# Redistributing the message-weight tiles over the three phases by strip parity, with new buffer placement, transposition grouping and back-loading

A Trainium2 kernel in raw Bass, reviewed for correctness before it was run.

## The reference

~~~python
import numpy as np
import jax
import jax.numpy as jnp
def _softmax(x, axis=-1):
    return jax.nn.softmax(x, axis=axis)
def _gelu(x):
    return jax.nn.gelu(x, approximate=True)
def _silu(x):
    return jax.nn.silu(x)
def _sigmoid(x):
    return jax.nn.sigmoid(x)
def _layernorm(x, axis=-1, eps=1e-05):
    m = jnp.mean(x, axis=axis, keepdims=True)
    v = jnp.var(x, axis=axis, keepdims=True)
    return (x - m) / jnp.sqrt(v + eps)
def _scatter_add(tgt, idx, src, axis=0):
    return tgt.at[idx].add(src)
def _segment_sum(src, seg, n):
    return jax.ops.segment_sum(src, seg, n)
kernel_name = 'mk_adj_preln_d2_adj_r2_2fbaab'
def setup_inputs(seed: int=0):
    np.random.seed(seed)
    _w = jnp.asarray
    def _rec_inputs():
        import jax
        import jax.numpy as jnp
        _gk = jax.random.key(seed)
        x = -0.0005207 + 1.001 * jax.random.normal(jax.random.fold_in(_gk, 1), (4096, 128), jnp.float32)
        _a = jax.random.bernoulli(jax.random.fold_in(_gk, 2), 0.00390625, (4096, 4096))
        _a = jnp.logical_or(_a, jnp.swapaxes(_a, -1, -2))
        _a = jnp.logical_or(_a, jnp.eye(4096, dtype=bool))
        _af = _a.astype(jnp.float32)
        _af = _af * jax.random.uniform(jax.random.fold_in(_gk, 3), (4096, 4096), jnp.float32, 0.05, 5.41998)
        adj = _af
        return (x, adj)
    x, adj = _rec_inputs()
    def _L0_gnn_setup():
        import jax, jax.numpy as jnp
        import numpy as np
        N = 4096
        C = 128
        key = jax.random.key(seed)
        k1, k2, k3 = jax.random.split(key, 3)
        x = jax.random.normal(k1, (N, C), dtype=jnp.float32)
        evals = jax.random.uniform(k2, (N,), dtype=jnp.float32)
        evecs = jax.random.normal(k3, (N, N), dtype=jnp.float32)
        t = jnp.ones((1,), dtype=jnp.float32)
        return {'x': x, 'evals': evals, 'evecs': evecs, 't': t}
    _L0_gnn_all = _L0_gnn_setup()
    _L0_gnn_in = {k: v for k, v in _L0_gnn_all.items() if k in ('evals', 't')}
    del _L0_gnn_all
    def _L1_gnn_setup():
        import jax, jax.numpy as jnp
        import numpy as np
        N = 4096
        D = 128
        CUTOFF = 1.0
        MU = 1.0
        SIGMA = 0.5
        def sensitivity(r, mu, sigma):
            return jnp.exp(-(1.0 / r - 1.0 / mu) ** 2 / (2.0 * sigma * sigma))
        key = jax.random.key(seed)
        k_z, k_d, k_w = jax.random.split(key, 3)
        z = jax.random.normal(k_z, (N, D), dtype=jnp.float32)
        dist_matrix = jax.random.uniform(k_d, (N, N), dtype=jnp.float32) * 2.0 + 0.05
        W = jax.random.normal(k_w, (D, D), dtype=jnp.float32)
        B = jnp.zeros((D,), dtype=jnp.float32)
        return {'z': z, 'dist_matrix': dist_matrix, 'W': W, 'B': B}
    _L1_gnn_all = _L1_gnn_setup()
    _L1_gnn_in = {k: v for k, v in _L1_gnn_all.items() if k in ('W', 'B')}
    del _L1_gnn_all
    return {'x': x, 'adj': adj, 'L0_gnn_evals': _L0_gnn_in['evals'], 'L0_gnn_t': _L0_gnn_in['t'], 'L1_gnn_W': _L1_gnn_in['W'], 'L1_gnn_B': _L1_gnn_in['B']}
def reference(x, adj, L0_gnn_evals, L0_gnn_t, L1_gnn_W, L1_gnn_B):
    import jax
    import jax.numpy as jnp
    def _L0_gnn_ref(x, evals, evecs, t):
        import jax, jax.numpy as jnp
        import numpy as np
        N = 4096
        C = 128
        t_eff = jnp.clip(t[0], 1e-08, None)
        x_spec = jnp.einsum('nk,nc->kc', evecs, x)
        coefs = jnp.exp(-evals * t_eff)[:, None]
        out = jnp.einsum('nk,kc->nc', evecs, coefs * x_spec)
        return out
    def _L1_gnn_ref(z, dist_matrix, W, B):
        import jax, jax.numpy as jnp
        import numpy as np
        N = 4096
        D = 128
        CUTOFF = 1.0
        MU = 1.0
        SIGMA = 0.5
        def sensitivity(r, mu, sigma):
            return jnp.exp(-(1.0 / r - 1.0 / mu) ** 2 / (2.0 * sigma * sigma))
        msg = z @ W + B
        sens = sensitivity(dist_matrix, MU, SIGMA)
        weights = jnp.where(dist_matrix < CUTOFF, sens, 0.0)
        return weights @ msg
    h = jnp.maximum(_layernorm(x, axis=-1), 0.0)
    x = x + _L0_gnn_ref(h, L0_gnn_evals, adj, L0_gnn_t)
    h = jnp.maximum(_layernorm(x, axis=-1), 0.0)
    x = x + _L1_gnn_ref(h, adj, L1_gnn_W, L1_gnn_B)
    return x
_drawn_inputs = setup_inputs
def setup_inputs(seed=0):
    import zlib
    import numpy as np
    out = dict(_drawn_inputs(seed))
    spreads = {'L1_gnn_B': (0.0, 0.8)}
    factors = {'L1_gnn_W': 8.0}
    for name, (base, spread) in spreads.items():
        noise = np.random.default_rng([zlib.crc32(name.encode()), seed]).standard_normal(out[name].shape)
        drawn = base * np.exp(spread * noise) if base else spread * noise
        out[name] = jnp.asarray(drawn.astype(out[name].dtype))
    for name, factor in factors.items():
        out[name] = (out[name] * factor).astype(out[name].dtype)
    return out
~~~

## The kernel before

This version passed the check below.

Parts that the change does not touch are left out, as marked.

~~~python
import concourse.bass as bass
from concourse import mybir
from contextlib import ExitStack
def adjacency_diffusion_message_kernel(nc: bass.Bass, x_in: bass.AP, adj: bass.AP, evals: bass.AP, t_in: bass.AP,
                                       w_in: bass.AP, b_in: bass.AP, out: bass.AP):
    fp32 = mybir.dt.float32
    ALU = mybir.AluOpType
    ACT = mybir.ActivationFunctionType
    P = 128
    N, C = x_in.shape
    BLOCKS = 4
    ROWS = BLOCKS * P
    TILES = 8
    COLS = TILES * P
    CHUNKS = N // ROWS
    STRIPS = N // COLS
    UNITS = CHUNKS * STRIPS
    BODY = 8
    BODIES = UNITS // BODY
    SPECTRUM, DIFFUSE, MESSAGE, DRAIN = range(4)
    N_W = {SPECTRUM: 3, DIFFUSE: 2, MESSAGE: 3}
    FIRST_W = {DIFFUSE: 0, SPECTRUM: 2, MESSAGE: 5}
    STORED = FIRST_W[MESSAGE]
    GROUPS = TILES // 2
    QUADS = 4
    B32 = 32
    R_BLOCKS = ROWS // B32
    RING = 4
    LOADS = UNITS // RING
    MSG_LAG = 4
    AHEAD = 3
    EPS = 1e-5
    T_MIN = 1e-8
    R_TINY = float(2.0 ** -30)
    SIGN_OFF = 0x7FFFFFFF
    assert FIRST_W[SPECTRUM] == N_W[DIFFUSE] == 2 and TILES * B32 * QUADS == COLS
    assert STORED == N_W[SPECTRUM] + N_W[DIFFUSE] and STORED + N_W[MESSAGE] == TILES
    TURNED = N_W[SPECTRUM]
    adj_full = adj.rearrange("(n b p) (k c) -> n k p b c", b=BLOCKS, p=P, c=COLS)
    adj_quads = adj.rearrange("(n r i) (k q c) -> n k q i r c", r=R_BLOCKS, i=B32, q=QUADS, c=COLS // QUADS)
    ev_quads = evals.rearrange("(k q t j) -> k t q j", q=QUADS, t=TILES, j=B32)
    x_chunks = x_in.rearrange("(n b p) c -> n p b c", b=BLOCKS, p=P)
    out_chunks = out.rearrange("(n b p) c -> n p b c", b=BLOCKS, p=P)
    w_dram = nc.dram_tensor("weights_t", [CHUNKS, STRIPS, P, STORED, ROWS], fp32).ap()
    ctx = ExitStack()
    with ctx:
        def sb(name, shape):
            return ctx.enter_context(nc.sbuf_tensor(name, shape, fp32))
        def sem(name):
            return ctx.enter_context(nc.semaphore(name))
        unit = sb("unit", [P, RING, BLOCKS * COLS])
        unit_full = unit[:, :, :].rearrange("p r (b c) -> p r b c", b=BLOCKS)
        unit_quads = unit[:, :, :].rearrange("p r (b c) -> p r b c", b=R_BLOCKS)
        MSG_COLS = 4 * B32
        BACK = STORED - 1
        E_PART = R_BLOCKS * MSG_COLS
        unit_msg = unit[:, :, 0:E_PART].rearrange("p r (b c) -> p r b c", b=R_BLOCKS)
        w_back = unit[:, :, E_PART:E_PART + BACK * ROWS].rearrange("p r (t n) -> p r t n", t=BACK)
        x = sb("x", [P, CHUNKS, BLOCKS, C])
        h = sb("h", [P, CHUNKS, BLOCKS, C])
        msg = h[:, :, :, :].rearrange("p n b c -> p (n b) c")
        adj_t = sb("adj_t", [P, 2, TILES, ROWS])
        work = sb("work", [P, 32 * ROWS])
        s = work[:, 0:STRIPS * TILES * C].rearrange("p (t c) -> p t c", c=C)
        STAGE_AT = (8, 11)
        MAG_AT = {SPECTRUM: (None, None, 14, 17), DIFFUSE: (20, 24, 26, 30), MESSAGE: (8, 11, 0, 20)}
        WEIGHT_AT = {SPECTRUM: (20, 23, 26, 29), DIFFUSE: (22, 14, 17, 28), MESSAGE: (3, 24, 14, 17)}
        def work_tiles(at, n):
            return work[:, at * ROWS:(at + n) * ROWS]
        def mag(phase, slot):
            if phase == SPECTRUM and slot < 2:
                return adj_t[:, 1, 3 * slot:3 * slot + N_W[SPECTRUM], :].rearrange("p t n -> p (t n)")
            return work_tiles(MAG_AT[phase][slot], N_W[phase])
        def weight(phase, slot):
            return work_tiles(WEIGHT_AT[phase][slot], N_W[phase])
        def stage(slot):
            return work_tiles(STAGE_AT[slot], N_W[SPECTRUM])
        spec_t = sb("spec_t", [P, TILES, P])
        acc_t = sb("acc_t", [P, ROWS])
        h2 = sb("h2", [P, BLOCKS, C])
        h2_t = sb("h2_t", [P, TILES, P])
        ident = sb("ident", [P, P])
        w_sb = sb("w_sb", [C, C])
# ... lines 84 to 96 left out
        ps = ctx.enter_context(nc.psum_tensor("ps", [P, 8, 512], fp32))
        x_here = [sem(f"x_here{c}") for c in range(CHUNKS)]
        small_here = sem("small_here")
        ident_ready = sem("ident_ready")
# ... lines 101 to 106 left out
        spectrum_used = sem("spectrum_used")
        turned = sem("turned")
        copied = sem("copied")
        diffuse_turned = sem("diffuse_turned")
# ... lines 111 to 152 left out
        def count(phase, b, j):
            return phase * UNITS + BODY * b + j
        def late(phase, first, j, lag):
            return phase - 1 if first and j < lag else phase
        def tails(phase, b, first, j):
            found = [(phase, 2 * b, j - 4)] if phase != DRAIN else []
            if not first:
                found += [(phase, 2 * (b - 1), j + 4), (phase, 2 * (b - 1) + 1, j)]
            elif phase > 0:
                found += [(phase - 1, CHUNKS - 2, j + 4), (phase - 1, CHUNKS - 1, j)]
            return [f for f in found if f[0] in (DIFFUSE, MESSAGE) and f[2] >= 1]
        def ended_strip(phase, b, first):
            if phase == SPECTRUM and not first:
                return b - 1
            if phase == DIFFUSE and first:
                return STRIPS - 1
            return None
        def w_tiles(phase):
            return slice(0, N_W[phase])
        def from_adj(ph):
            return adj_t[:, :, w_tiles(ph), :].rearrange("p s t n -> p s (t n)")
        unit_tiles = unit[:, :, :].rearrange("p r (bq t j) -> p r t bq j", t=TILES, j=B32)
        def strip_of(phase, b, first, j, step):
            return b - 1 if not first else BODIES - 1
        def parity(j, step):
            return 1 if step == j else 0
        def tail_bank(phase, chunk_parity):
            return chunk_parity + (2 if phase == DIFFUSE else 0)
        def w_back_last(slot):
            return adj_t[:, 0, TILES - RING + slot, :]
        def turn_bank(jj, t):
            return 4 + (TURNED * jj + t) % 4
        block = ctx.enter_context(nc.Block())
        @block.sync
        def _(sp):
            def load_weights(bb, jj):
                sp.wait_ge(x_here[0], 16)
                sp.wait_ge(w_stored[jj % RING], 16 * (LOADS + BODY // RING * bb + jj // RING + 1))
                if isinstance(bb, int) and bb == 0 and jj == 0:
                    for i in range(RING):
                        sp.wait_ge(w_stored[i], 16 * LOADS)
                if not (isinstance(bb, int) and bb == 0 and jj < RING):
                    sp.wait_ge(message_done, BODY * bb + jj - RING + 1)
                elif jj == 0:
                    sp.wait_ge(diffuse_done, GROUPS * (UNITS - 1))
                src = w_dram[2 * bb + jj // STRIPS, jj % STRIPS]
                sp.dma_start(w_back[:, jj % RING], src[:, 0:BACK, :]).then_inc(w_here[jj % RING], 16)
                sp.dma_start(w_back_last(jj % RING), src[:, BACK, :]).then_inc(w_here[jj % RING], 16)
            def period(phase, b, first, j):
                g = count(phase, b, j)
                u = BODY * b + j
                slot = j % RING
                if late(phase, first, j, 7) == SPECTRUM:
                    f = FIRST_W[SPECTRUM]
                    jj = (j - 7) % BODY
                    bb = b if j >= 7 else (BODIES - 1 if first else b - 1)
                    sp.wait_ge(copied, TURNED * (BODY * bb + jj + 1))
                    sp.dma_start(w_dram[jj, bb][:, f:f + N_W[SPECTRUM], :],
                                 stage(jj % 2).rearrange("p (t n) -> p t n", n=ROWS)).then_inc(w_stored[jj % RING], 16)
                if late(phase, first, j, 7) == DIFFUSE:
                    jj = (j - 7) % BODY
                    bb = b if j >= 7 else (BODIES - 1 if first else b - 1)
                    f = FIRST_W[DIFFUSE]
                    sp.wait_ge(weight_done, count(DIFFUSE, bb, jj) + 1)
                    sp.dma_start(w_dram[2 * bb + jj // STRIPS, jj % STRIPS][:, f:f + N_W[DIFFUSE], :],
                                 weight(DIFFUSE, jj % RING).rearrange("p (t n) -> p t n", n=ROWS))\
                        .then_inc(w_stored[jj % RING], 16)
                if phase != DRAIN:
                    old = late(phase, first, j, RING)
                    if old == SPECTRUM:
                        sp.wait_ge(spectrum_used, g - RING + 1)
                        sp.wait_ge(z_done, g - RING + 1)
                    elif old == DIFFUSE:
                        sp.wait_ge(diffuse_turned, GROUPS * (g - RING - UNITS) + GROUPS)
                    elif old == MESSAGE:
                        sp.wait_ge(message_turned, u - RING + 1)
                    if phase == SPECTRUM:
                        sp.dma_start(unit_full[:, slot], adj_full[j, b]).then_inc(unit_here[slot], 16)
                    else:
                        for q in range(QUADS):
                            src = adj_quads[2 * b + j // STRIPS, j % STRIPS, q]
                            dst = unit_quads if phase == DIFFUSE else unit_msg
                            if phase == MESSAGE:
                                src = src[:, :, TILES * B32 - MSG_COLS:TILES * B32]
                            sp.dma_start(dst[q * B32:(q + 1) * B32, slot], src).then_inc(unit_here[slot], 16)
                if phase == MESSAGE and first and j < RING:
                    load_weights(0, j)
                if late(phase, first, j, 4) == MESSAGE and not (phase == MESSAGE and first and j < 2 * RING):
                    load_weights(b if j >= 4 else (BODIES - 1 if first else b - 1), (j - 4) % BODY)
            sp.dma_start(x[:, 0], x_chunks[0]).then_inc(x_here[0], 16)
            for i in range(BLOCKS - 1):
                sp.dma_start(unit_full[:, 0, i], adj_full[0, 0][:, i]).then_inc(first_here[i], 16)
            sp.dma_start(unit_full[:, 0, BLOCKS - 1], adj_full[0, 0][:, BLOCKS - 1]).then_inc(unit_here[0], 16)
            sp.dma_start(x[:, 1], x_chunks[1]).then_inc(x_here[1], 16)
            for j in range(1, BODY):
                period(SPECTRUM, 0, True, j)
                if j + 1 < CHUNKS:
                    sp.dma_start(x[:, j + 1], x_chunks[j + 1]).then_inc(x_here[j + 1], 16)
            with sp.Fori(1, BODIES) as b:
                for j in range(BODY):
                    period(SPECTRUM, b, False, j)
            bodies(sp, DIFFUSE, period)
            bodies(sp, MESSAGE, period)
            bodies(sp, DRAIN, period, 4)
        @block.gpsimd
        def _(pool):
# ... lines 259 to 265 left out
        def _(act):
            def copy_unit(phase, b, first, j):
                if late(phase, first, j, 4) != SPECTRUM:
                    return
                jj = (j - 4) % BODY
                bb = b if j >= 4 else (BODIES - 1 if first else b - 1)
                if not (phase == SPECTRUM and first and j < 6):
                    act.wait_ge(w_stored[(jj - 2) % RING], 16 * (BODY // RING * bb + (jj - 2) // RING + 1))
                for t in range(TURNED):
                    act.wait_ge(turned, TURNED * (BODY * bb + jj) + t + 1)
                    nc.scalar.activation(stage(jj % 2)[:, t * ROWS:(t + 1) * ROWS], ps[:, turn_bank(jj, t), :],
                                         ACT.Copy).then_inc(copied, 1)
            def mag_unit(phase, b, first, j):
                u = BODY * b + j
                act.wait_ge(diffuse_turned, GROUPS * u + 1)
                if first and j < RING:
                    act.wait_ge(turned, TURNED * (UNITS - RING + j + 1))
                else:
                    act.wait_ge(weight_done, UNITS + u - RING + 1)
                nc.scalar.activation(mag(DIFFUSE, j % RING), from_adj(DIFFUSE)[:, j % 2],
                                     ACT.Abs).then_inc(abs_done, 1)
            def ln_unit(phase, b, first, j):
                ph = late(phase, first, j, 1)
                if ph not in (SPECTRUM, DIFFUSE, MESSAGE):
                    return
                g = count(phase, b, j) - 1
                slot = (j - 1) % RING
                if ph == SPECTRUM:
                    act.wait_ge(mag_done, g + 1)
                elif ph == DIFFUSE:
                    act.wait_ge(abs_done, g - UNITS + 1)
                else:
                    act.wait_ge(mag_done, g - UNITS + 1)
                old = late(phase, first, j, 1 + RING)
                bb = b if j >= 1 + RING else (b - 1 if not first else BODIES - 1)
                loads = BODY // RING * bb + ((j - 1 - RING) % BODY) // RING + 1
                if ph == old == SPECTRUM:
                    act.wait_ge(turned, TURNED * (g - RING + 1))
                elif ph == old == DIFFUSE:
                    act.wait_ge(w_stored[slot], 16 * (LOADS + loads))
                elif old == SPECTRUM:
                    if slot in (0, 3):
                        act.wait_ge(turned, TURNED * (UNITS - 2 if slot == 0 else UNITS))
                    else:
                        act.wait_ge(weight_done, UNITS - 2 + slot)
                elif old == DIFFUSE and slot == 0:
                    act.wait_ge(diffuse_done, GROUPS * UNITS)
                elif old == DIFFUSE and slot == 1:
                    act.wait_ge(weight_done, 2 * UNITS - 1)
                elif old == DIFFUSE:
                    act.wait_ge(w_stored[slot - 1], 16 * 2 * LOADS)
                elif old == MESSAGE:
                    act.wait_ge(message_done, g - RING - MESSAGE * UNITS + 1)
                nc.scalar.activation(weight(ph, slot), mag(ph, slot), ACT.Ln,
                                     bias=tiny_sb[:, :]).then_inc(ln_done, 1)
            def square_unit(phase, b, first, j):
                ph = late(phase, first, j, 2)
# ... lines 323 to 326 left out
                act.wait_ge(z_done, g + 1)
                nc.scalar.activation(weight(ph, slot), mag(ph, slot), ACT.Square).then_inc(sq_done, 1)
            def inv_unit(phase, b, first, j):
                ph = late(phase, first, j, 1)
# ... lines 331 to 334 left out
                act.wait_ge(ln_done, g + 1)
                nc.scalar.activation(weight(ph, slot), weight(ph, slot), ACT.Exp,
                                     scale=-1.0).then_inc(inv_done, 1)
            def exp_unit(phase, b, first, j):
# ... lines 339 to 343 left out
                act.wait_ge(sq_done, g + 1)
                nc.scalar.activation(weight(ph, slot), weight(ph, slot), ACT.Exp,
                                     scale=-2.0).then_inc(exp_done, 1)
            def rstd_start(n, par):
# ... lines 348 to 354 left out
            def period(phase, b, first, j):
                if phase == SPECTRUM and first and j + 1 < CHUNKS:
                    rstd_start(j + 1, (j + 1) % 2)
                strip = ended_strip(phase, b, first)
# ... lines 359 to 363 left out
                for ph, chunk, step in tails(phase, b, first, j):
                    n = chunk + (CHUNKS if ph == MESSAGE else 0)
                    if (ph, step) in ((DIFFUSE, 1), (MESSAGE, 4)):
                        par = parity(j, step)
                        if ph == DIFFUSE:
                            act.wait_ge(diffuse_done, GROUPS * STRIPS * (chunk + 1))
                        else:
                            act.wait_ge(message_done, STRIPS * (chunk + 1))
                        act.wait_ge(acc_turned, n)
                        nc.scalar.activation(acc_t[:, :], ps[:, par, :], ACT.Copy).then_inc(acc_copied, 1)
                    if (ph, step) == (DIFFUSE, 4):
                        par = parity(j, step)
                        act.wait_ge(h2_turned, chunk + 1)
                        nc.scalar.activation(
                            h2_t[:, :, :].rearrange("p t (a q j) -> p a q t j", a=2, q=2)[:, par],
                            ps[:, tail_bank(ph, par), :].rearrange("p (q t j) -> p q t j", q=2, t=TILES), ACT.Relu).then_inc(h2t_ready, 1)
                    if (ph, step) == (MESSAGE, 6):
                        act.wait_ge(out_ready, chunk + 1)
# ... lines 382 to 389 left out
                for ph, chunk, step in tails(phase, b, first, j):
                    if (ph, step) == (DIFFUSE, 2):
                        rstd_start(CHUNKS + chunk, parity(j, step))
                if phase == SPECTRUM and first and j == 5:
                    act.wait_ge(ev_transposed, 1)
# ... lines 395 to 399 left out
            rstd_start(0, 0)
            for k in range(STRIPS):
                act.dma_start(ev_rows[k * TILES:(k + 1) * TILES, :].rearrange("t (q j) -> t q j", q=QUADS),
                              ev_quads[k]).then_inc(small_here, 16)
            act.dma_start(t_sb[:, :], t_in.partition_broadcast(P)).then_inc(small_here, 16)
# ... lines 405 to 409 left out
            bodies(act, DRAIN, period, 7)
            act.wait_ge(out_stored, 16 * CHUNKS)
        @block.vector
        def _(dve):
            def diffuse_turn(b, first, j, q):
                u = BODY * b + j
                if q == 0:
                    dve.wait_ge(unit_here[j % RING],
                                16 * (LOADS + QUADS * (BODY // RING * b + j // RING + 1)))
                if not (first and j < 2):
                    dve.wait_ge(diffuse_done, GROUPS * (u - 2) + q + 1)
                if q == 0 and first and j == 1:
                    dve.wait_ge(weight_done, UNITS - 2)
                if q == 0 and not (first and j < 2):
                    dve.wait_ge(z_done, UNITS + u - 1)
                src = unit_quads[:, j % RING, :, 2 * q * B32:(2 * q + 2) * B32].rearrange("p r (t i) -> p t r i", t=2)
                dst = adj_t[:, j % 2, 2 * q:2 * q + 2, :].rearrange("p t (r i) -> p t r i", i=B32)
                nc.vector.transpose(dst, src).then_inc(diffuse_turned, 1)
            def message_turn(b, first, j):
                dve.wait_ge(unit_here[j % RING],
                            16 * (LOADS + QUADS * (LOADS + BODY // RING * b + j // RING + 1)))
                if first and j < 2:
                    dve.wait_ge(diffuse_done, GROUPS * (UNITS - 1 + j))
                dve.wait_ge(z_done, 2 * UNITS + BODY * b + j - 1)
                nc.vector.transpose(
                    adj_t[:, j % 2, w_tiles(MESSAGE), :].rearrange("p t (r i) -> p t r i", i=B32),
                    unit_msg[:, j % RING, :, MSG_COLS - N_W[MESSAGE] * B32:MSG_COLS]
                    .rearrange("p r (t i) -> p t r i", i=B32)).then_inc(message_turned, 1)
            def mag_unit(phase, b, first, j):
                u = BODY * b + j
                dst = mag(phase, j % RING)
                if not (phase == SPECTRUM and first and j < RING):
                    dve.wait_ge(weight_done, count(phase, b, j) - RING + 1)
                if phase == SPECTRUM:
                    if first and j == 0:
                        for i in range(BLOCKS - 1):
                            dve.wait_ge(first_here[i], 16)
                    dve.wait_ge(unit_here[j % RING], 16 * (BODY // RING * b + j // RING + 1))
                    dst = dst.rearrange("p (t bq j) -> p t bq j", t=N_W[SPECTRUM], j=B32)
                    src = unit_tiles[:, j % RING, FIRST_W[SPECTRUM]:FIRST_W[MESSAGE]]
                else:
                    dve.wait_ge(message_turned, u + 1)
                    if first and j < 2:
                        for i in range(RING):
                            dve.wait_ge(w_stored[i], 16 * LOADS)
                    if first and j == 2:
                        dve.wait_ge(diffuse_done, GROUPS * UNITS)
                    if first and j == 3:
                        dve.wait_ge(w_stored[0], 16 * 2 * LOADS)
                    src = from_adj(phase)[:, j % 2]
                nc.vector.tensor_scalar(dst.bitcast(mybir.dt.int32), src.bitcast(mybir.dt.int32), SIGN_OFF, None,
                                        ALU.bitwise_and).then_inc(mag_done, 1)
            def z_unit(phase, b, first, j):
                ph = late(phase, first, j, 1)
                if ph not in (SPECTRUM, DIFFUSE, MESSAGE):
                    return
                g, slot = count(phase, b, j) - 1, (j - 1) % RING
                dve.wait_ge(inv_done, g + 1)
                if ph == SPECTRUM:
                    rows = [(unit_tiles[:, slot, FIRST_W[SPECTRUM] + t],
                             *(buf(ph, slot)[:, t * ROWS:(t + 1) * ROWS].rearrange("p (bq j) -> p bq j", j=B32)
                               for buf in (mag, weight))) for t in range(N_W[SPECTRUM])]
                else:
                    rows = [(from_adj(ph)[:, (j - 1) % 2], mag(ph, slot), weight(ph, slot))]
                for r, z, inv in rows:
                    last = nc.vector.scalar_tensor_tensor(out=z, in0=r, scalar=1.0, in1=inv, op0=ALU.subtract,
                                                          op1=ALU.mult)
                last.then_inc(z_done, 1)
            def mask_unit(phase, b, first, j):
                ph = late(phase, first, j, 3)
# ... lines 480 to 482 left out
                dve.wait_ge(exp_done, g + 1)
                nc.vector.scalar_tensor_tensor(out=weight(ph, slot), in0=mag(ph, slot), scalar=0.0,
                                               in1=weight(ph, slot), op0=ALU.is_lt,
                                               op1=ALU.mult).then_inc(weight_done, 1)
            def ln_stats(n, par, rows):
                nc.vector.memset(newton[:, par, 1:2], 0.0)
                for i in range(BLOCKS):
                    last = nc.vector.bn_stats(bn[:, par, i], rows[:, i])
                last.then_inc(bn_done, 1)
                dve.wait_ge(bn_done, n + 1)
# ... lines 493 to 495 left out
                last.then_inc(mv_done, 1)
            def ln_apply(n, par, rows, centred):
                dve.wait_ge(rstd0_done, n + 1)
                nc.vector.tensor_tensor(newton[:, par], rstd0[:, par], rstd0[:, par], ALU.mult).then_inc(nr1_done, 1)
# ... lines 500 to 508 left out
                for i in range(BLOCKS):
                    last = nc.vector.tensor_scalar(centred[:, i], rows[:, i], mv[:, par, i, 0:1],
                                                   rstd[:, par, i:i + 1], ALU.subtract, ALU.mult)
                last.then_inc(centred_done, 1)
# ... lines 513 to 515 left out
            def ln_x_apply(c):
                ln_apply(c, c % 2, x[:, c], h[:, c])
                dve.wait_ge(centred_done, c + 1)
                nc.vector.tensor_scalar(h[:, c], h[:, c], 0.0, None, ALU.max).then_inc(h_ready, 1)
            def period(phase, b, first, j):
                strip = ended_strip(phase, b, first)
# ... lines 522 to 529 left out
                for ph, chunk, step in tails(phase, b, first, j):
# ... lines 531 to 547 left out
                    if (ph, step) == (MESSAGE, 5):
                        dve.wait_ge(acc_turned, CHUNKS + chunk + 1)
                        nc.vector.tensor_tensor(x[:, chunk], x[:, chunk], bank, ALU.add).then_inc(out_ready, 1)
                if phase == DIFFUSE:
# ... lines 552 to 568 left out
                if phase == SPECTRUM and first and j == 4:
                    dve.wait_ge(small_here, 16 * (STRIPS + 3))
                    nc.vector.tensor_scalar(t_neg[:, :], t_sb[:, :], T_MIN, -1.0, ALU.max, ALU.mult)\
                        .then_inc(t_ready, 1)
# ... lines 573 to 580 left out
        def _(pe):
            def turn_unit(phase, b, first, j):
# ... lines 583 to 585 left out
                bb = b if j >= 4 else (BODIES - 1 if first else b - 1)
                pe.wait_ge(weight_done, BODY * bb + jj + 1)
                for t in range(TURNED):
                    n = TURNED * (BODY * bb + jj) + t
                    if not (isinstance(n, int) and n < 4):
                        pe.wait_ge(copied, n - 3)
                    for i in range(BLOCKS):
                        at = t * ROWS + i * P
                        last = nc.tensor.transpose(ps[:, turn_bank(jj, t), i * P:(i + 1) * P],
                                                   weight(SPECTRUM, jj % RING)[:, at:at + P], ident[:, :])
                    last.then_inc(turned, 1)
            def spectrum_period(phase, b, first, j):
                if first and j == 4:
                    pe.wait_ge(ident_ready, 2)
                if first and j == 5:
                    pe.wait_ge(small_here, 16 * (STRIPS + 3))
                    nc.tensor.transpose(ps[:, 2, 0:N // P], ev_rows[:, :], ident[0:N // P, 0:N // P])\
                        .then_inc(ev_transposed, 1)
                if not first or j > 0:
                    pe.wait_ge(unit_here[j % RING], 16 * (BODY // RING * b + j // RING + 1))
                turn_unit(phase, b, first, j)
                if first:
                    pe.wait_ge(h_ready, j + 1)
                elif j == 0:
                    pe.wait_ge(spec_copied, b)
                for i in range(BLOCKS):
                    if first and j == 0:
                        pe.wait_ge(first_here[i] if i < BLOCKS - 1 else unit_here[0], 16)
                    for half in range(2):
                        last = nc.tensor.matmul(ps[:, half, :], h[:, j, i, :],
# ... lines 616 to 619 left out
            def strip_tail(phase, b, first, j):
                strip = ended_strip(phase, b, first)
                if strip is None or j != 1:
                    return
                pe.wait_ge(spec_copied, strip + 1)
                pe.wait_ge(coef_ready, 1)
                for t in range(TILES):
                    last = nc.tensor.transpose(ps[:, 2 + t // 4, (t % 4) * P:(t % 4 + 1) * P],
                                               spec_t[:, t, :], ident[:, :])
                last.then_inc(spec_turned, 1)
            def diffuse_sum(b, first, j, q):
                u = BODY * b + j
                strip = j % STRIPS
                acc = j // STRIPS
                pe.wait_ge(diffuse_turned, GROUPS * u + q + 1)
                if q == 0 and first and j == 0:
                    pe.wait_ge(spec_copied, STRIPS)
                if q == 0 and first and j < STRIPS:
                    pe.wait_ge(s_ready, strip + 1)
                if q == 0 and strip == 0 and not first:
                    pe.wait_ge(acc_copied, 2 * b + acc - 1)
                for t in range(2):
                    tile = 2 * q + t
                    last = nc.tensor.matmul(ps[:, acc, :], s[:, strip * TILES + tile, :], adj_t[:, j % 2, tile, :],
                                            start=(strip == 0 and tile == 0),
                                            stop=(strip == STRIPS - 1 and tile == TILES - 1))
                last.then_inc(diffuse_done, 1)
            def turn_acc(ph, chunk, bank):
                n = chunk + (CHUNKS if ph == MESSAGE else 0)
                pe.wait_ge(acc_copied, n + 1)
                for i in range(BLOCKS):
                    last = nc.tensor.transpose(ps[:, bank, i * P:(i + 1) * P], acc_t[:, i * P:(i + 1) * P],
                                               ident[:, :])
                last.then_inc(acc_turned, 1)
            def chunk_tails(phase, b, first, j):
                for ph, chunk, step in tails(phase, b, first, j):
                    par = parity(j, step)
                    bank = tail_bank(ph, par)
                    if (ph, step) == (DIFFUSE, 1):
                        if first and ph == phase:
                            pe.wait_ge(s_ready, STRIPS)
                        turn_acc(ph, chunk, bank)
                    if (ph, step) == (DIFFUSE, 3):
                        pe.wait_ge(centred_done, CHUNKS + chunk + 1)
                        for i in range(BLOCKS):
                            last = nc.tensor.transpose(ps[:, bank, i * P:(i + 1) * P], h2[:, i], ident[:, :])
                        last.then_inc(h2_turned, 1)
                    if (ph, step, par) == (DIFFUSE, 4, 1):
                        k = strip_of(phase, b, first, j, step)
                        pe.wait_ge(h2t_ready, chunk + 1)
                        if ph == phase and first:
                            pe.wait_ge(copied, TURNED * UNITS)
                        for t in range(TILES):
                            last = nc.tensor.matmul(ps[:, 4 + t // 4, (t % 4) * P:(t % 4 + 1) * P],
                                                    h2_t[:, t, :],
# ... lines 675 to 678 left out
            def diffuse_period(phase, b, first, j):
                turn_unit(phase, b, first, j)
                for q in range(GROUPS):
                    diffuse_sum(b, first, j, q)
                    if q == 1:
                        strip_tail(phase, b, first, j)
                        chunk_tails(phase, b, first, j)
            def stored_sum(bb, jj):
                strip, acc, slot = jj % STRIPS, jj // STRIPS, jj % RING
                start = isinstance(bb, int) and bb == 0
                if strip == 0:
                    pe.wait_ge(acc_copied, CHUNKS - 1 if start and acc == 0 else CHUNKS)
                if start and acc == 0:
                    pe.wait_ge(msg_ready, strip + 1)
                pe.wait_ge(w_here[slot], 32 * (BODY // RING * bb + jj // RING + 1))
                for t in range(STORED):
                    nc.tensor.matmul(ps[:, acc, :], msg[:, strip * TILES + t, :],
                                     w_back[:, slot, t, :] if t < BACK else w_back_last(slot),
                                     start=(strip == 0 and t == 0), stop=False)
            def message_sum(phase, b, first, j):
                if phase == MESSAGE and first and j < AHEAD:
                    stored_sum(0, j)
                if late(phase, first, j, MSG_LAG) != MESSAGE:
                    return
                g = count(phase, b, j) - MSG_LAG
                jj = (j - MSG_LAG) % BODY
                bb = b if j >= MSG_LAG else (BODIES - 1 if first else b - 1)
                strip, acc, slot = jj % STRIPS, jj // STRIPS, jj % RING
                if not (phase == MESSAGE and first and jj < AHEAD):
                    stored_sum(bb, jj)
                pe.wait_ge(weight_done, g + 1)
                for t in range(STORED, TILES):
                    last = nc.tensor.matmul(ps[:, acc, :], msg[:, strip * TILES + t, :],
                                            weight(MESSAGE, slot)[:, (t - STORED) * ROWS:(t - STORED + 1) * ROWS],
                                            start=False, stop=(strip == STRIPS - 1 and t == TILES - 1))
                last.then_inc(message_done, 1)
            def message_period(phase, b, first, j):
                message_sum(phase, b, first, j)
                chunk_tails(phase, b, first, j)
            def drain_period(phase, b, first, j):
                message_sum(phase, b, first, j)
                chunk_tails(phase, b, first, j)
            bodies(pe, SPECTRUM, spectrum_period)
            bodies(pe, DIFFUSE, diffuse_period)
            bodies(pe, MESSAGE, message_period)
            bodies(pe, DRAIN, drain_period, 7)
_INS = ["x", "adj", "L0_gnn_evals", "L0_gnn_t", "L1_gnn_W", "L1_gnn_B"]
def kernel(**inputs):
# ... lines 727 to 732 left out
    for name in _INS:
        a = _np.ascontiguousarray(inputs[name])
        arrays[f"in_{name}_dram"] = a
        args.append(nc.dram_tensor(f"in_{name}_dram", a.shape, _mybir.dt.from_np(a.dtype), kind="ExternalInput").ap())
    rows, cols = arrays["in_x_dram"].shape
    out = nc.dram_tensor("out_dram", (rows, cols), _mybir.dt.float32, kind="ExternalOutput").ap()
    adjacency_diffusion_message_kernel(nc, *args, out)
# ... lines 740 to 742 left out
~~~

## The change

The message weights of each adjacency unit are computed in three passes, and this version evens out the work. Even strips compute tiles 0 and 4 in DIFFUSE and 5 to 7 in MESSAGE, odd strips compute tile 0 in DIFFUSE and 4 to 7 in MESSAGE, and SPECTRUM always computes 1 to 3. DIFFUSE transposes tiles `q` and `q + GROUPS` together, so the first group already holds everything its weight chain needs. MESSAGE reloads four or five stored tiles per unit, with the fifth tile of even slots placed in a spare tile of `adj_t`. The scratch layout in `work` and the phase-change waits are moved to fit.

~~~diff
--- before.py
+++ after.py
@@ -17,11 +17,11 @@
     UNITS = CHUNKS * STRIPS
     BODY = 8
     BODIES = UNITS // BODY
     SPECTRUM, DIFFUSE, MESSAGE, DRAIN = range(4)
-    N_W = {SPECTRUM: 3, DIFFUSE: 2, MESSAGE: 3}
-    FIRST_W = {DIFFUSE: 0, SPECTRUM: 2, MESSAGE: 5}
-    STORED = FIRST_W[MESSAGE]
+    W_TILES = {SPECTRUM: ((1, 2, 3), (1, 2, 3)), DIFFUSE: ((0, 4), (0,)), MESSAGE: ((5, 6, 7), (4, 5, 6, 7))}
+    TURNED = len(W_TILES[SPECTRUM][0])
+    RAW = 4
     GROUPS = TILES // 2
     QUADS = 4
     B32 = 32
     R_BLOCKS = ROWS // B32
@@ -32,17 +32,19 @@
     EPS = 1e-5
     T_MIN = 1e-8
     R_TINY = float(2.0 ** -30)
     SIGN_OFF = 0x7FFFFFFF
-    assert FIRST_W[SPECTRUM] == N_W[DIFFUSE] == 2 and TILES * B32 * QUADS == COLS
-    assert STORED == N_W[SPECTRUM] + N_W[DIFFUSE] and STORED + N_W[MESSAGE] == TILES
-    TURNED = N_W[SPECTRUM]
+    assert TILES * B32 * QUADS == COLS and RAW == GROUPS
+    def n_w(phase, slot):
+        return len(W_TILES[phase][slot % 2])
+    def n_stored(slot):
+        return TILES - n_w(MESSAGE, slot)
     adj_full = adj.rearrange("(n b p) (k c) -> n k p b c", b=BLOCKS, p=P, c=COLS)
     adj_quads = adj.rearrange("(n r i) (k q c) -> n k q i r c", r=R_BLOCKS, i=B32, q=QUADS, c=COLS // QUADS)
     ev_quads = evals.rearrange("(k q t j) -> k t q j", q=QUADS, t=TILES, j=B32)
     x_chunks = x_in.rearrange("(n b p) c -> n p b c", b=BLOCKS, p=P)
     out_chunks = out.rearrange("(n b p) c -> n p b c", b=BLOCKS, p=P)
-    w_dram = nc.dram_tensor("weights_t", [CHUNKS, STRIPS, P, STORED, ROWS], fp32).ap()
+    w_dram = nc.dram_tensor("weights_t", [CHUNKS, STRIPS, P, TILES - n_w(MESSAGE, 0), ROWS], fp32).ap()
     ctx = ExitStack()
     with ctx:
         def sb(name, shape):
             return ctx.enter_context(nc.sbuf_tensor(name, shape, fp32))
@@ -50,32 +52,30 @@
             return ctx.enter_context(nc.semaphore(name))
         unit = sb("unit", [P, RING, BLOCKS * COLS])
         unit_full = unit[:, :, :].rearrange("p r (b c) -> p r b c", b=BLOCKS)
         unit_quads = unit[:, :, :].rearrange("p r (b c) -> p r b c", b=R_BLOCKS)
-        MSG_COLS = 4 * B32
-        BACK = STORED - 1
-        E_PART = R_BLOCKS * MSG_COLS
+        E_PART = RAW * ROWS
         unit_msg = unit[:, :, 0:E_PART].rearrange("p r (b c) -> p r b c", b=R_BLOCKS)
-        w_back = unit[:, :, E_PART:E_PART + BACK * ROWS].rearrange("p r (t n) -> p r t n", t=BACK)
+        w_back = unit[:, :, E_PART:].rearrange("p r (t n) -> p r t n", t=TILES - RAW)
         x = sb("x", [P, CHUNKS, BLOCKS, C])
         h = sb("h", [P, CHUNKS, BLOCKS, C])
         msg = h[:, :, :, :].rearrange("p n b c -> p (n b) c")
         adj_t = sb("adj_t", [P, 2, TILES, ROWS])
         work = sb("work", [P, 32 * ROWS])
         s = work[:, 0:STRIPS * TILES * C].rearrange("p (t c) -> p t c", c=C)
         STAGE_AT = (8, 11)
-        MAG_AT = {SPECTRUM: (None, None, 14, 17), DIFFUSE: (20, 24, 26, 30), MESSAGE: (8, 11, 0, 20)}
-        WEIGHT_AT = {SPECTRUM: (20, 23, 26, 29), DIFFUSE: (22, 14, 17, 28), MESSAGE: (3, 24, 14, 17)}
+        MAG_AT = {SPECTRUM: (None, None, 14, 17), DIFFUSE: (20, 24, 26, 30), MESSAGE: (8, 0, 11, 20)}
+        WEIGHT_AT = {SPECTRUM: (20, 23, 26, 29), DIFFUSE: (22, 14, 17, 19), MESSAGE: (4, 24, 14, 28)}
         def work_tiles(at, n):
             return work[:, at * ROWS:(at + n) * ROWS]
         def mag(phase, slot):
             if phase == SPECTRUM and slot < 2:
-                return adj_t[:, 1, 3 * slot:3 * slot + N_W[SPECTRUM], :].rearrange("p t n -> p (t n)")
-            return work_tiles(MAG_AT[phase][slot], N_W[phase])
+                return adj_t[:, 1, TURNED * slot:TURNED * (slot + 1), :].rearrange("p t n -> p (t n)")
+            return work_tiles(MAG_AT[phase][slot], n_w(phase, slot))
         def weight(phase, slot):
-            return work_tiles(WEIGHT_AT[phase][slot], N_W[phase])
+            return work_tiles(WEIGHT_AT[phase][slot], n_w(phase, slot))
         def stage(slot):
-            return work_tiles(STAGE_AT[slot], N_W[SPECTRUM])
+            return work_tiles(STAGE_AT[slot], TURNED)
         spec_t = sb("spec_t", [P, TILES, P])
         acc_t = sb("acc_t", [P, ROWS])
         h2 = sb("h2", [P, BLOCKS, C])
         h2_t = sb("h2_t", [P, TILES, P])
@@ -166,21 +166,23 @@
                 return b - 1
             if phase == DIFFUSE and first:
                 return STRIPS - 1
             return None
-        def w_tiles(phase):
-            return slice(0, N_W[phase])
-        def from_adj(ph):
-            return adj_t[:, :, w_tiles(ph), :].rearrange("p s t n -> p s (t n)")
+        def from_adj(phase, slot):
+            if phase == DIFFUSE:
+                return adj_t[:, slot % 2, 0:GROUPS * (n_w(phase, slot) - 1) + 1:GROUPS, :]
+            return adj_t[:, slot % 2, 0:n_w(phase, slot), :]
+        def by_tile(buffer):
+            return buffer.rearrange("p (t n) -> p t n", n=ROWS)
+        def w_back_last(slot):
+            return adj_t[:, 0, TILES - RING + slot, :]
         unit_tiles = unit[:, :, :].rearrange("p r (bq t j) -> p r t bq j", t=TILES, j=B32)
         def strip_of(phase, b, first, j, step):
             return b - 1 if not first else BODIES - 1
         def parity(j, step):
             return 1 if step == j else 0
         def tail_bank(phase, chunk_parity):
             return chunk_parity + (2 if phase == DIFFUSE else 0)
-        def w_back_last(slot):
-            return adj_t[:, 0, TILES - RING + slot, :]
         def turn_bank(jj, t):
             return 4 + (TURNED * jj + t) % 4
         block = ctx.enter_context(nc.Block())
         @block.sync
@@ -195,29 +197,27 @@
                     sp.wait_ge(message_done, BODY * bb + jj - RING + 1)
                 elif jj == 0:
                     sp.wait_ge(diffuse_done, GROUPS * (UNITS - 1))
                 src = w_dram[2 * bb + jj // STRIPS, jj % STRIPS]
-                sp.dma_start(w_back[:, jj % RING], src[:, 0:BACK, :]).then_inc(w_here[jj % RING], 16)
-                sp.dma_start(w_back_last(jj % RING), src[:, BACK, :]).then_inc(w_here[jj % RING], 16)
+                sp.dma_start(w_back[:, jj % RING], src[:, 0:TILES - RAW, :]).then_inc(w_here[jj % RING], 16)
+                if n_stored(jj) > TILES - RAW:
+                    sp.dma_start(w_back_last(jj % RING), src[:, TILES - RAW, :]).then_inc(w_here[jj % RING], 16)
             def period(phase, b, first, j):
                 g = count(phase, b, j)
                 u = BODY * b + j
                 slot = j % RING
                 if late(phase, first, j, 7) == SPECTRUM:
-                    f = FIRST_W[SPECTRUM]
                     jj = (j - 7) % BODY
                     bb = b if j >= 7 else (BODIES - 1 if first else b - 1)
                     sp.wait_ge(copied, TURNED * (BODY * bb + jj + 1))
-                    sp.dma_start(w_dram[jj, bb][:, f:f + N_W[SPECTRUM], :],
-                                 stage(jj % 2).rearrange("p (t n) -> p t n", n=ROWS)).then_inc(w_stored[jj % RING], 16)
+                    sp.dma_start(w_dram[jj, bb][:, 1:1 + TURNED, :], by_tile(stage(jj % 2)))\
+                        .then_inc(w_stored[jj % RING], 16)
                 if late(phase, first, j, 7) == DIFFUSE:
                     jj = (j - 7) % BODY
                     bb = b if j >= 7 else (BODIES - 1 if first else b - 1)
-                    f = FIRST_W[DIFFUSE]
                     sp.wait_ge(weight_done, count(DIFFUSE, bb, jj) + 1)
-                    sp.dma_start(w_dram[2 * bb + jj // STRIPS, jj % STRIPS][:, f:f + N_W[DIFFUSE], :],
-                                 weight(DIFFUSE, jj % RING).rearrange("p (t n) -> p t n", n=ROWS))\
-                        .then_inc(w_stored[jj % RING], 16)
+                    sp.dma_start(w_dram[2 * bb + jj // STRIPS, jj % STRIPS][:, 0:GROUPS * (n_w(DIFFUSE, jj) - 1) + 1:GROUPS, :],
+                                 by_tile(weight(DIFFUSE, jj % RING))).then_inc(w_stored[jj % RING], 16)
                 if phase != DRAIN:
                     old = late(phase, first, j, RING)
                     if old == SPECTRUM:
                         sp.wait_ge(spectrum_used, g - RING + 1)
@@ -232,9 +232,9 @@
                         for q in range(QUADS):
                             src = adj_quads[2 * b + j // STRIPS, j % STRIPS, q]
                             dst = unit_quads if phase == DIFFUSE else unit_msg
                             if phase == MESSAGE:
-                                src = src[:, :, TILES * B32 - MSG_COLS:TILES * B32]
+                                src = src[:, :, (TILES - RAW) * B32:TILES * B32]
                             sp.dma_start(dst[q * B32:(q + 1) * B32, slot], src).then_inc(unit_here[slot], 16)
                 if phase == MESSAGE and first and j < RING:
                     load_weights(0, j)
                 if late(phase, first, j, 4) == MESSAGE and not (phase == MESSAGE and first and j < 2 * RING):
@@ -281,9 +281,9 @@
                 if first and j < RING:
                     act.wait_ge(turned, TURNED * (UNITS - RING + j + 1))
                 else:
                     act.wait_ge(weight_done, UNITS + u - RING + 1)
-                nc.scalar.activation(mag(DIFFUSE, j % RING), from_adj(DIFFUSE)[:, j % 2],
+                nc.scalar.activation(by_tile(mag(DIFFUSE, j % RING)), from_adj(DIFFUSE, j),
                                      ACT.Abs).then_inc(abs_done, 1)
             def ln_unit(phase, b, first, j):
                 ph = late(phase, first, j, 1)
                 if ph not in (SPECTRUM, DIFFUSE, MESSAGE):
@@ -303,18 +303,20 @@
                     act.wait_ge(turned, TURNED * (g - RING + 1))
                 elif ph == old == DIFFUSE:
                     act.wait_ge(w_stored[slot], 16 * (LOADS + loads))
                 elif old == SPECTRUM:
-                    if slot in (0, 3):
-                        act.wait_ge(turned, TURNED * (UNITS - 2 if slot == 0 else UNITS))
+                    if slot == 0:
+                        act.wait_ge(turned, TURNED * (UNITS - 2))
                     else:
-                        act.wait_ge(weight_done, UNITS - 2 + slot)
+                        act.wait_ge(weight_done, UNITS - 1 if slot == 1 else UNITS)
                 elif old == DIFFUSE and slot == 0:
                     act.wait_ge(diffuse_done, GROUPS * UNITS)
                 elif old == DIFFUSE and slot == 1:
                     act.wait_ge(weight_done, 2 * UNITS - 1)
+                elif old == DIFFUSE and slot == 2:
+                    act.wait_ge(w_stored[1], 16 * 2 * LOADS)
                 elif old == DIFFUSE:
-                    act.wait_ge(w_stored[slot - 1], 16 * 2 * LOADS)
+                    act.wait_ge(weight_done, 2 * UNITS)
                 elif old == MESSAGE:
                     act.wait_ge(message_done, g - RING - MESSAGE * UNITS + 1)
                 nc.scalar.activation(weight(ph, slot), mag(ph, slot), ACT.Ln,
                                      bias=tiny_sb[:, :]).then_inc(ln_done, 1)
@@ -421,20 +423,20 @@
                 if q == 0 and first and j == 1:
                     dve.wait_ge(weight_done, UNITS - 2)
                 if q == 0 and not (first and j < 2):
                     dve.wait_ge(z_done, UNITS + u - 1)
-                src = unit_quads[:, j % RING, :, 2 * q * B32:(2 * q + 2) * B32].rearrange("p r (t i) -> p t r i", t=2)
-                dst = adj_t[:, j % 2, 2 * q:2 * q + 2, :].rearrange("p t (r i) -> p t r i", i=B32)
+                src = unit_quads[:, j % RING].rearrange("p r (h q i) -> p q h r i", h=2, i=B32)[:, q]
+                dst = adj_t[:, j % 2].rearrange("p (h q) (r i) -> p q h r i", h=2, i=B32)[:, q]
                 nc.vector.transpose(dst, src).then_inc(diffuse_turned, 1)
             def message_turn(b, first, j):
                 dve.wait_ge(unit_here[j % RING],
                             16 * (LOADS + QUADS * (LOADS + BODY // RING * b + j // RING + 1)))
                 if first and j < 2:
                     dve.wait_ge(diffuse_done, GROUPS * (UNITS - 1 + j))
                 dve.wait_ge(z_done, 2 * UNITS + BODY * b + j - 1)
                 nc.vector.transpose(
-                    adj_t[:, j % 2, w_tiles(MESSAGE), :].rearrange("p t (r i) -> p t r i", i=B32),
-                    unit_msg[:, j % RING, :, MSG_COLS - N_W[MESSAGE] * B32:MSG_COLS]
+                    from_adj(MESSAGE, j).rearrange("p t (r i) -> p t r i", i=B32),
+                    unit_msg[:, j % RING, :, (RAW - n_w(MESSAGE, j)) * B32:]
                     .rearrange("p r (t i) -> p t r i", i=B32)).then_inc(message_turned, 1)
             def mag_unit(phase, b, first, j):
                 u = BODY * b + j
                 dst = mag(phase, j % RING)
@@ -444,20 +446,21 @@
                     if first and j == 0:
                         for i in range(BLOCKS - 1):
                             dve.wait_ge(first_here[i], 16)
                     dve.wait_ge(unit_here[j % RING], 16 * (BODY // RING * b + j // RING + 1))
-                    dst = dst.rearrange("p (t bq j) -> p t bq j", t=N_W[SPECTRUM], j=B32)
-                    src = unit_tiles[:, j % RING, FIRST_W[SPECTRUM]:FIRST_W[MESSAGE]]
+                    dst = dst.rearrange("p (t bq j) -> p t bq j", t=TURNED, j=B32)
+                    src = unit_tiles[:, j % RING, 1:1 + TURNED]
                 else:
                     dve.wait_ge(message_turned, u + 1)
-                    if first and j < 2:
+                    if first and j in (0, 2):
                         for i in range(RING):
                             dve.wait_ge(w_stored[i], 16 * LOADS)
-                    if first and j == 2:
+                    if first and j == 1:
                         dve.wait_ge(diffuse_done, GROUPS * UNITS)
                     if first and j == 3:
                         dve.wait_ge(w_stored[0], 16 * 2 * LOADS)
-                    src = from_adj(phase)[:, j % 2]
+                    src = from_adj(phase, j)
+                    dst = by_tile(dst)
                 nc.vector.tensor_scalar(dst.bitcast(mybir.dt.int32), src.bitcast(mybir.dt.int32), SIGN_OFF, None,
                                         ALU.bitwise_and).then_inc(mag_done, 1)
             def z_unit(phase, b, first, j):
                 ph = late(phase, first, j, 1)
@@ -465,13 +468,13 @@
                     return
                 g, slot = count(phase, b, j) - 1, (j - 1) % RING
                 dve.wait_ge(inv_done, g + 1)
                 if ph == SPECTRUM:
-                    rows = [(unit_tiles[:, slot, FIRST_W[SPECTRUM] + t],
+                    rows = [(unit_tiles[:, slot, 1 + t],
                              *(buf(ph, slot)[:, t * ROWS:(t + 1) * ROWS].rearrange("p (bq j) -> p bq j", j=B32)
-                               for buf in (mag, weight))) for t in range(N_W[SPECTRUM])]
+                               for buf in (mag, weight))) for t in range(TURNED)]
                 else:
-                    rows = [(from_adj(ph)[:, (j - 1) % 2], mag(ph, slot), weight(ph, slot))]
+                    rows = [(from_adj(ph, slot), by_tile(mag(ph, slot)), by_tile(weight(ph, slot)))]
                 for r, z, inv in rows:
                     last = nc.vector.scalar_tensor_tensor(out=z, in0=r, scalar=1.0, in1=inv, op0=ALU.subtract,
                                                           op1=ALU.mult)
                 last.then_inc(z_done, 1)
@@ -637,10 +640,9 @@
                 if q == 0 and first and j < STRIPS:
                     pe.wait_ge(s_ready, strip + 1)
                 if q == 0 and strip == 0 and not first:
                     pe.wait_ge(acc_copied, 2 * b + acc - 1)
-                for t in range(2):
-                    tile = 2 * q + t
+                for tile in (q, q + GROUPS):
                     last = nc.tensor.matmul(ps[:, acc, :], s[:, strip * TILES + tile, :], adj_t[:, j % 2, tile, :],
                                             start=(strip == 0 and tile == 0),
                                             stop=(strip == STRIPS - 1 and tile == TILES - 1))
                 last.then_inc(diffuse_done, 1)
@@ -689,12 +691,13 @@
                 if strip == 0:
                     pe.wait_ge(acc_copied, CHUNKS - 1 if start and acc == 0 else CHUNKS)
                 if start and acc == 0:
                     pe.wait_ge(msg_ready, strip + 1)
-                pe.wait_ge(w_here[slot], 32 * (BODY // RING * bb + jj // RING + 1))
-                for t in range(STORED):
+                n_loads = 2 if n_stored(slot) > TILES - RAW else 1
+                pe.wait_ge(w_here[slot], 16 * n_loads * (BODY // RING * bb + jj // RING + 1))
+                for t in range(n_stored(slot)):
                     nc.tensor.matmul(ps[:, acc, :], msg[:, strip * TILES + t, :],
-                                     w_back[:, slot, t, :] if t < BACK else w_back_last(slot),
+                                     w_back[:, slot, t, :] if t < TILES - RAW else w_back_last(slot),
                                      start=(strip == 0 and t == 0), stop=False)
             def message_sum(phase, b, first, j):
                 if phase == MESSAGE and first and j < AHEAD:
                     stored_sum(0, j)
@@ -706,11 +709,12 @@
                 strip, acc, slot = jj % STRIPS, jj // STRIPS, jj % RING
                 if not (phase == MESSAGE and first and jj < AHEAD):
                     stored_sum(bb, jj)
                 pe.wait_ge(weight_done, g + 1)
-                for t in range(STORED, TILES):
+                stored = n_stored(slot)
+                for t in range(stored, TILES):
                     last = nc.tensor.matmul(ps[:, acc, :], msg[:, strip * TILES + t, :],
-                                            weight(MESSAGE, slot)[:, (t - STORED) * ROWS:(t - STORED + 1) * ROWS],
+                                            by_tile(weight(MESSAGE, slot))[:, t - stored, :],
                                             start=False, stop=(strip == STRIPS - 1 and t == TILES - 1))
                 last.then_inc(message_done, 1)
             def message_period(phase, b, first, j):
                 message_sum(phase, b, first, j)
~~~

## The check

The check is the build for the chip, then a run in the instruction-level simulator with its race detector on. The run must end, and the outputs must be finite and agree with the reference within bounds. The ways it can end:

A. it passes
B. a data race: two accesses to the same memory (SBUF, PSUM or DRAM) that nothing orders, a PSUM bank conflict among them
C. a semaphore race: a wait that different increments can meet, or an increment or clear that is not ordered with a wait and can change what the wait sees
D. deadlock or hang: instructions wait on each other for ever, whether the build finds the cycle, the simulator stops, or the run times out
E. NaN or inf turns up in an output or on the way
F. wrong values: finite, but they differ from the reference by more than the check allows
G. a read of memory that was never written or still holds another tile's data, or an access out of bounds
H. the build refuses the kernel: no space, an operand or instruction that the hardware rules do not allow, or a check of the builder such as low-precision accumulation
I. the chip stops the program with an error

## The review, before the run

Constants: 32 units per phase, `RING` 4, `GROUPS` 4, `LOADS` 8. Numbers below are units within a phase.

**Tile cover.** `STRIPS` and `RING` are both 4, so slot parity equals strip parity in DIFFUSE and MESSAGE. Even strips get {0,4}+{1,2,3}+{5,6,7}; odd strips get {0}+{1,2,3}+{4..7}. The strided store `0:GROUPS * (n_w(DIFFUSE, jj) - 1) + 1:GROUPS` selects rows 0,4 or row 0. `w_dram` has five tiles, enough for both. Safe.

**Shapes.** `E_PART` is 2048 of 4096 columns, leaving exactly four tiles for `w_back`. The new `(h q i)` view puts tiles q and q+4 in one transpose of unchanged shape. MESSAGE takes raw columns from 32 (even) or 0 (odd), which are tiles 5 or 4. The matmul order `(q, q + GROUPS)` still starts at tile 0 and stops at tile 7. Safe.

**`w_here`.** Even slots get two DMAs per load and odd slots one. `16 * n_loads * (...)` matches on every trip.

**`work`, within a phase.** DIFFUSE uses 14-15, 17-19, 19-20, 20-22, 22-24, 24-25, 26-28 and 30-31. MESSAGE uses 0-4, 4-7, 8-11, 11-14, 14-17, 20-24, 24-28 and 28-32. Neither overlaps itself or a live `s` or stage.

**SPECTRUM to DIFFUSE.**
- Magnitudes wait for `turned` of units 28 to 31.
- Weight slot 0 (22-24) waits for `turned` through unit 29.
- Slot 1 lies on old magnitude slot 2 and waits `weight_done` 31. Slots 2 and 3 lie on old magnitude slot 3 and wait 32. Safe.

**DIFFUSE to MESSAGE.**
- Magnitude slots 0 and 2 replace the stages after `w_stored` reaches 128.
- Magnitude slot 1 and weight slot 0 replace `s` after `diffuse_done` 128.
- Magnitude slot 3 waits `w_stored[0]` 256, covering 20-24.
- Weight slot 1 (24-28) waits `weight_done` 63, slot 2 waits `w_stored[1]` 256, slot 3 waits `weight_done` 64. All cover the last old reader.

**Deadlock.** DVE already waits for `diffuse_done` 128 in `message_turn` at j=1, so the moved wait adds no dependency. SP stores unit 28 at MESSAGE j=3 and unit 29 at j=4 without needing the consumers that wait for them.

**`adj_t`, the place that deserves least trust.** `w_back_last(slot)` is `adj_t[:, 0, TILES - RING + slot, :]`, so slot 0 writes `adj_t[:, 0, 4]`. Formerly DIFFUSE's weight chain read only tiles 0 and 1, so tile 4 had only PE readers. `from_adj(DIFFUSE, even)` is now the slice `0:5:4`, tiles 0 **and 4**. ACT reads tile 4 in `ACT.Abs`, and DVE reads it again in `z_unit`.

The last even DIFFUSE unit is 30. Its `z_unit` has lag 1, so it runs in DVE period j=7 of the last body, after ACT's Abs, Ln and Exp raise `inv_done` to 63.

The first MESSAGE back-load writes this tile. Its only protection is `sp.wait_ge(diffuse_done, GROUPS * (UNITS - 1))`, which is 124: PE has finished units 0 to 30. PE reaches 124 with `diffuse_turned` 124 alone and waits for neither `abs_done` nor `z_done` of unit 30.

SP's other waits do not supply the order:
- The store at MESSAGE j=0 waits `weight_done` 58, the mask of unit 25.
- The raw load waits `diffuse_turned` 116.
- The `w_stored` waits are 144 for slot 0 and 128 for all.
- Unit 30's `diffuse_turn` waited `z_done` 61, which covers only unit 28.

DVE's own overwrite in `message_turn` does wait `z_done` 63, but the SP load does not wait for `message_turned`. The DMA into `adj_t[:, 0, 4]` is therefore unordered with ACT's Abs read of unit 30, and does not wait for DVE's z read either. A `z_done` wait of 63 before `load_weights(0, 0)` would be needed. Slot 2 uses tile 6, which only PE reads, and odd slots no longer load a fifth tile. Later slot 0 loads wait `message_done`.

**Numerics.** The formula is unchanged. If the load won, unit 30 would take wrong values for tile 4, but the missing order comes first.

A 0.07, B 0.85, C 0.01, D 0.01, E 0.01, F 0.02, G 0.01, H 0.02, I 0.00

Forecast: B

## The result

The version failed with a data race.

~~~text
RaceCondition: Single-core race (core 0)
WRITE(adj_t) without proper synchronization with prior op READ(adj_t) which is Activation instruction #426, but this WRITE is only synchronized with Activation instructions through #424. The current op is SDMA packets on HWDGE queue of SP (qSPDynamicHW) engines 0,1,2,3,4,5,6,7,8,9,10,11,12,13,14,15 (#234 on engine 0).
Prior Instruction I-1739 : ACT Activation wait:S[weight_done]>=R[Activation_tmp_1652] out=[dt.float32@work_set+13312:[[16384, 128], [1, 1024]]] in=[dt.float32@adj_t_set:[[8192, 128], [2048, 2], [1, 512]], 0, 1, 0] func=ActivationFunctionType.Abs  update:S[abs_done]++1
Current Instruction I-622 :  SP DMACopy out=[dt.float32@adj_t_set+2048:[[8192, 128], [1, 512]]] in=[dt.float32@weights_t_set+2048:[[2560, 128], [1, 512]]] queue=qSPDynamicHW mode=Copy oob_is_err=True cce_op=AluOpType.bypass single_packet=False ant_dge_precooked=True  update:S[w_here0]+=16
~~~

## The repair

A later version passed the same check. Against the failing version:

~~~diff
--- before.py
+++ after.py
@@ -168,19 +168,19 @@
                 return STRIPS - 1
             return None
         def from_adj(phase, slot):
             if phase == DIFFUSE:
                 return adj_t[:, slot % 2, 0:GROUPS * (n_w(phase, slot) - 1) + 1:GROUPS, :]
             return adj_t[:, slot % 2, 0:n_w(phase, slot), :]
         def by_tile(buffer):
             return buffer.rearrange("p (t n) -> p t n", n=ROWS)
         def w_back_last(slot):
-            return adj_t[:, 0, TILES - RING + slot, :]
+            return adj_t[:, 0, TILES - 2 + slot // 2, :]
         unit_tiles = unit[:, :, :].rearrange("p r (bq t j) -> p r t bq j", t=TILES, j=B32)
         def strip_of(phase, b, first, j, step):
             return b - 1 if not first else BODIES - 1
         def parity(j, step):
             return 1 if step == j else 0
         def tail_bank(phase, chunk_parity):
             return chunk_parity + (2 if phase == DIFFUSE else 0)
         def turn_bank(jj, t):
             return 4 + (TURNED * jj + t) % 4
~~~

## Why

**The two accesses.** The write in the message goes to `adj_t_set+2048`. A tile is 512 columns, so this is tile 4 of half 0. Its source is `weights_t_set+2048`, which is tile 4 of `w_dram[0, 0]`, and it updates `w_here0`. It is therefore the fifth stored tile of MESSAGE unit 0, issued by `load_weights(0, 0)` in trip j=0.

The read is the `ACT.Abs` of DIFFUSE. Its input `[2048, 2], [1, 512]` is tiles 0 and 4 of half 0. Its output offset 13312 is 26 × 512, which is `MAG_AT[DIFFUSE][2]`, so the unit has slot 2.

**How the overlap arose.** `W_TILES` gives even units tiles (0, 4) in DIFFUSE. `from_adj` therefore became `0:GROUPS * (n_w(phase, slot) - 1) + 1:GROUPS`, the slice 0:5:4. Before the change the weight chain of DIFFUSE read only tiles 0 and 1, and tiles 4 to 7 of half 0 had no reader but PE. `return adj_t[:, 0, TILES - RING + slot, :]` was moved but kept its formula, so slot 0 still lands in tile 4.

**What orders the two.** SP waits `sp.wait_ge(diffuse_done, GROUPS * (UNITS - 1))`, that is 124. PE raises this from `diffuse_turned` 121 to 124 for unit 30 and waits for neither `abs_done` nor `z_done` of that unit.

Behind those counts stands DVE. Its transpose for unit 30 waited `z_done` 32 + 30 - 1 = 61, which means the z steps of units 0 to 28 have finished. So these waits order Abs at least through unit 28 and give no order for unit 30. The slot 2 unit before that is 26, so the printed read is that of unit 30.

The other SP waits do not reach Abs of unit 30. Besides `x_here[0]` they are `weight_done` 58, `diffuse_turned` 116, and `w_stored` 144 for slot 0 and 128 for the rest. The tool confirms that the write is ordered only through an earlier ACT instruction.

By the same count the load does not wait for the `z_unit` read of unit 30 on DVE either. The message does not show that pair.

**The repair.** `TILES - 2 + slot // 2` sends slot 0 to tile 6 and slot 2 to tile 7. Odd slots make no such load, because `n_stored(jj) > TILES - RAW` is false for them.

- In DIFFUSE, the writer of tiles 6 and 7 is the DVE transpose and their reader is the PE matmul. `diffuse_done` 124 covers both through unit 30, the last user of half 0.
- In half 0, MESSAGE's `from_adj` touches only tiles 0 to 2.
- Slot 2 loads later in SP's program order and inherits the same wait. Reloads wait `message_done`.

The shared bytes are gone, so this is a cure and not a silenced check. The slot 0 move is the part that removes the fault. Slot 2 had to leave tile 6 only because slot 0 now takes it; tile 6 was not racing for slot 2. No wait changed.

**Not settled.** The lines left out keep instructions #424 and #426 from being counted out one by one. Unit 30 follows from the offsets and the waits. Whether the simulated values were wrong is not shown, since the run stopped at the race.

## On a chip

It can do harm on a chip: the overview page of the Trainium skill says that engines run in parallel, are ordered only by semaphores, and that unsynchronised access to the same memory is a real hazard. By the code, a load that lands early would give Abs or `z_unit` of unit 30 stored weights in place of adjacency in tile 4, hence wrong values. Whether the timing ever lets the load win against Abs is not run.

## The review in hindsight

The review was right in letter, place and mechanism. The deciding step was to compare the unchanged address in `w_back_last` with the new slice: "`from_adj(DIFFUSE, even)` is now the slice `0:5:4`, tiles 0 **and 4**". It then asked what `diffuse_done` 124 proves. It traced that count back through PE to `diffuse_turned` 124 and to `z_done` 61, and found unit 28 where unit 30 was needed.

Two small points remain. It worked out the DVE `z_unit` read in more detail than the `ACT.Abs` read, while the tool reported Abs; the review did name both. It also said that a `z_done` wait of 63 "would be needed". The repair passed with no new wait, by moving the tile to a place that only PE reads, so the wait was not a necessity, and before `load_weights(0, 0)` it would hang.

## What to carry to other kernels

When a change alters which part of a shared buffer an engine reads, list every other user that borrows "spare" parts of that buffer, including those whose lines stay the same. For each borrowed part, ask which readers its guarding semaphore really counts: here `diffuse_done` counted PE and said nothing of ACT on the same unit. Follow the wait back with numbers to the last unit it proves, and compare that with the last unit that reads. Moving the borrowed part to a place whose earlier readers and writers are all counted can cure such a race without a new wait.
